# A change to a kernel

A Trainium2 kernel in Tile for eight cores. Each change is traced through the code before it is run; then its result is given, and at the end why.

## The inputs

From the reference program:

~~~python
kernel_name = 'mk_recurrent_d1_jaxref_r2_96d178'
~~~

The reference program's inputs, by name, type and shape, before any split over the cores:

~~~text
L0_attn_x: bfloat16 [8, 1024, 512]
L0_attn_local_qkv_w: bfloat16 [512, 384]
L0_attn_sparse_qkv_w: bfloat16 [512, 384]
L0_attn_memory_bank: bfloat16 [64, 128]
L0_attn_memory_proj_w: bfloat16 [512, 128]
L0_attn_mem_out_w: bfloat16 [256, 128]
L0_attn_mem_out_b: bfloat16 [128]
L0_attn_pred_in_w: bfloat16 [512, 128]
L0_attn_pred_in_b: bfloat16 [128]
L0_attn_pred1_w: bfloat16 [128, 256]
L0_attn_pred1_b: bfloat16 [256]
L0_attn_pred2_w: bfloat16 [256, 128]
L0_attn_pred2_b: bfloat16 [128]
L0_attn_warboss_w: bfloat16 [512, 512]
L0_attn_warboss_b: bfloat16 [512]
L0_ffn_w1: bfloat16 [512, 2048]
L0_ffn_b1: bfloat16 [2048]
L0_ffn_w2: bfloat16 [2048, 512]
L0_ffn_b2: bfloat16 [512]
~~~

## The kernel

This version passes the check below.

~~~python
import concourse.tile as tile
from concourse import libnrt, mybir
from concourse.masks import make_identity
BF = mybir.dt.bfloat16
F32 = mybir.dt.float32
I32 = mybir.dt.int32
ALU = mybir.AluOpType
ACTF = mybir.ActivationFunctionType
AX = mybir.AxisListType
T = 1024
D = 512
H = 128
NT = T // 128
SCALE = float(H) ** -0.5
KTOP = 102
NCNT = 5
GROUPS = ((0, 5),), ((5, 3),)
NA = 5
def input_shard_spec():
    return {"L0_attn_x": (("core_a", "core_b", "hbm"), None, None)}
def kernel(tc, ins, outs):
    nc = tc.nc
    out = outs[0]
    I = {k[3:]: v for k, v in ins.items()}
    x = I["attn_x"]
    import contextlib
    es = contextlib.ExitStack()
    with es:
        cst = es.enter_context(tc.tile_pool(name="cst", bufs=1))
        wk = es.enter_context(tc.tile_pool(name="wk", bufs=2))
        ps = es.enter_context(tc.psum_pool(name="ps", bufs=2))
        dr = es.enter_context(tc.tile_pool(name="dr", bufs=1, space=_dram()))
        def ct(shape, dt=BF, name=None):
            return cst.tile(shape, dt, name=name, tag=name)
        xt = [ct([128, D], BF, f"x{i}") for i in range(NT)]
        for i in range(NT):
            (nc.sync if i % 2 == 0 else nc.scalar).dma_start(out=xt[i][:], in_=x[0, i * 128:(i + 1) * 128, :])
        def load(shape, name, src, eng=nc.sync):
            t = ct(shape, BF, name)
            eng.dma_start(out=t[:], in_=src)
            return t
        def chunks(w):
            return w.rearrange("(c p) n -> p c n", p=128)
        wqkv_s = load([128, 4, 384], "wqkvs", chunks(I["attn_sparse_qkv_w"]))
        wpi = load([128, 4, 128], "wpi", chunks(I["attn_pred_in_w"]))
        bsm = ct([128, 5], BF, "bsm")
        for j, k in enumerate(["attn_pred_in_b", "attn_mem_out_b", "attn_pred2_b"]):
            nc.sync.dma_start(out=bsm[:, j:j + 1], in_=I[k].rearrange("(p c) -> p c", c=1))
        nc.sync.dma_start(out=bsm[:, 3:5], in_=I["attn_pred1_b"].rearrange("(c p) -> p c", p=128))
        wp1 = load([128, 256], "wp1", I["attn_pred1_w"][:, :])
        wqkv_l = load([128, 4, 384], "wqkvl", chunks(I["attn_local_qkv_w"]))
        b1 = load([128, 16], "b1", I["ffn_b1"].rearrange("(c p) -> p c", p=128))
        w1 = [load([128, 4, 512], f"w1_{j}", chunks(I["ffn_w1"][:, j * 512:(j + 1) * 512])) for j in range(4)]
        wmem = load([128, 4, 128], "wmem", chunks(I["attn_memory_proj_w"]))
        mb = load([64, 128], "mb", I["attn_memory_bank"][:, :])
        mo = load([128, 2, 128], "mo", chunks(I["attn_mem_out_w"]))
        wp2 = load([128, 2, 128], "wp2", chunks(I["attn_pred2_w"]))
        w2 = [load([128, 4, 512], f"w2_{j}", chunks(I["ffn_w2"][j * 512:(j + 1) * 512, :])) for j in range(4)]
        wb = load([128, 4, 512], "wb", chunks(I["attn_warboss_w"]))
        b2r = load([128, 512], "b2r", I["ffn_b2"][:].partition_broadcast(128))
        wbr = load([1, 512], "wbr", I["attn_warboss_b"].rearrange("(p n) -> p n", p=1))
        ident = ct([128, 128], BF, "ident")
        make_identity(nc, ident[:])
        ones1 = ct([128, 1], BF, "ones1")
        nc.gpsimd.memset(ones1[:], 1.0)
        onesr = ct([1, 128], BF, "onesr")
        nc.gpsimd.memset(onesr[:], 1.0)
        halfc = ct([128, 8], F32, "halfc")
        nc.gpsimd.memset(halfc[:], 0.5)
        nhalf = ct([128, 8], F32, "nhalf")
        nc.gpsimd.memset(nhalf[:], -0.5)
        mone = ct([128, 8], F32, "mone")
        nc.gpsimd.memset(mone[:], -1.0)
        iota8 = ct([128, 8], F32, "iota8")
        for j in range(8):
            nc.gpsimd.memset(iota8[:, j:j + 1], float(j))
        warm = ct([128, 512], BF, "warm")
        nc.vector.memset(warm[:], 0.0)
        def warm_up(n, src, tag="S"):
            p = ps.tile([128, T if tag == "S" else 512], F32, name=tag, tag=tag)
            for _ in range(n):
                nc.tensor.matmul(p[:, 0:512], src[:, 0:128], src[:, 0:512], start=True, stop=True)
        warm_up(11, warm)
        xnT = ct([128, 4, T], BF, "xnT")
        def layernorm(i):
            st = wk.tile([128, 6], F32, name="st")
            mv = wk.tile([128, 2], F32, name="mv")
            nc.vector.bn_stats(out=st[:], in_=xt[i][:])
            nc.vector.bn_aggr(out=mv[:], in_=st[:])
            rs = wk.tile([128, 2], F32, name="rs")
            nc.gpsimd.tensor_scalar(rs[:, 1:2], mv[:, 1:2], 1e-5, None, ALU.add)
            nc.gpsimd.tensor_tensor(out=rs[:, 0:1], in0=rs[:, 1:2], in1=nhalf[:, 0:1], op=ALU.pow)
            xn = wk.tile([128, D], BF, name="xn")
            nc.vector.tensor_scalar(xn[:], xt[i][:], mv[:, 0:1], rs[:, 0:1], ALU.subtract, ALU.mult)
            tp = ps.tile([128, NT, 128], BF, name="at", tag="at")
            for c in range(4):
                nc.tensor.transpose(tp[:, c, :], xn[:, c * 128:(c + 1) * 128], ident[:])
            nc.scalar.copy(out=xnT[:, :, i * 128:(i + 1) * 128], in_=tp[:, 0:4, :])
            if i < 4:
                warm_up(2, xn)
        def proj_half(dst, w_ap, n, evac):
            p = ps.tile([128, 512], F32, name="mm", tag="mm")
            for c in range(4):
                nc.tensor.matmul(p[:], w_ap(c), xnT[:, c, n * 512:(n + 1) * 512], start=c == 0, stop=c == 3)
            evac(dst[:, n * 512:(n + 1) * 512], p[:])
        qs, ks = ct([128, T], BF, "qs"), ct([128, T], BF, "ks")
        ql, kl = ct([128, T], BF, "ql"), ct([128, T], BF, "kl")
        h1 = ct([128, T], BF, "h1")
        h2 = ct([128, 2, T], BF, "h2")
        xp = ct([128, T], BF, "xp")
        kn = ct([128, NT, 132], BF, "kn")
        combT = ct([128, 4, T], BF, "combT")
        nc.gpsimd.memset(kn[:, :, 128:129], 1.0)
        def vscale(o, i):
            nc.vector.tensor_scalar(o, i, SCALE, None, ALU.mult)
        def vcopy(o, i):
            nc.vector.tensor_copy(out=o, in_=i)
        def hidden(n, evac):
            proj_half(h1, lambda c: wpi[:, c, :], n, evac)
        v = ct([128, NT, 256], BF, "v")
        def values(i, copy):
            p = ps.tile([128, 512], F32, name="mm", tag="mm")
            for k in range(2):
                for h, w in enumerate((wqkv_l, wqkv_s)):
                    for c in range(4):
                        nc.tensor.matmul(p[:, k * 256 + h * 128:k * 256 + (h + 1) * 128], xnT[:, c, (i + k) * 128:(i + k + 1) * 128],
                                         w[:, c, 256:384], start=c == 0, stop=c == 3)
            copy(out=v[:, i:i + 2, :], in_=p[:].rearrange("p (k f) -> p k f", k=2))
        for n in range(2):
            for i in range(n * 4, n * 4 + 4):
                layernorm(i)
            if n:
                hidden(0, lambda o, i: nc.scalar.activation(out=o, in_=i, func=ACTF.Identity, bias=bsm[:, 0:1], scale=1.0))
                values(0, nc.scalar.copy)
                values(2, nc.scalar.copy)
            proj_half(ks, lambda c: wqkv_s[:, c, 128:256], n, lambda o, i: nc.scalar.copy(out=o, in_=i))
            proj_half(qs, lambda c: wqkv_s[:, c, 0:128], n, vscale)
            tp = ps.tile([128, NT, 128], BF, name="at", tag="at")
            for j in range(4):
                nc.tensor.transpose(tp[:, j, :], ks[:, (n * 4 + j) * 128:(n * 4 + j + 1) * 128], ident[:])
            nc.scalar.copy(out=kn[:, n * 4:n * 4 + 4, 0:128], in_=tp[:, 0:4, :])
        pc = ps.tile([128, 512], F32, name="mm", tag="mm")
        for i in range(NT):
            nc.tensor.matmul(pc[:, 0:129], kn[:, i, 0:128], kn[:, i, 0:129], start=i == 0, stop=i == NT - 1)
        C = ct([128, 132], BF, "C")
        nc.vector.tensor_scalar(C[:, 0:129], pc[:, 0:129], 1.0 / T, None, ALU.mult)
        cq = ct([128, T], BF, "cq")
        for n in range(2):
            p = ps.tile([128, 512], F32, name="mm", tag="mm")
            sl = slice(n * 512, (n + 1) * 512)
            nc.tensor.matmul(p[:], C[:, 0:128], qs[:, sl], start=True, stop=True)
            nc.vector.tensor_tensor(out=cq[:, sl], in0=p[:], in1=qs[:, sl], op=ALU.mult)
        pm = ps.tile([128, 512], F32, name="mm", tag="mm")
        for i in range(NT):
            sl = slice(i * 128, (i + 1) * 128)
            nc.tensor.matmul(pm[:, i:i + 1], cq[:, sl], ones1[:], start=True, stop=True)
            nc.tensor.matmul(pm[:, 8 + i:9 + i], qs[:, sl], C[:, 128:129], start=True, stop=True)
        mom = ct([128, 16], F32, "mom")
        nc.vector.tensor_copy(out=mom[:], in_=pm[:, 0:16])
        sd = ct([128, 8], F32, "sd")
        t0 = ct([128, 8], F32, "t0")
        nc.gpsimd.tensor_tensor(out=sd[:], in0=mom[:, 8:16], in1=mom[:, 8:16], op=ALU.mult)
        nc.gpsimd.tensor_tensor(out=sd[:], in0=mom[:, 0:8], in1=sd[:], op=ALU.subtract)
        nc.gpsimd.tensor_scalar(sd[:], sd[:], 1e-12, None, ALU.max)
        nc.gpsimd.tensor_tensor(out=sd[:], in0=sd[:], in1=halfc[:], op=ALU.pow)
        nc.gpsimd.tensor_scalar(t0[:], sd[:], 1.2816, None, ALU.mult)
        nc.gpsimd.tensor_tensor(out=t0[:], in0=t0[:], in1=mom[:, 8:16], op=ALU.add)
        negm = ct([128, NT], F32, "negm")
        Pt = [ct([128, T], F32, f"P{i}") for i in range(NT)]
        kth, pick, fix = (ct([128, NT], F32, n) for n in ("kth", "pick", "fix"))
        nc.gpsimd.memset(fix[:], 0.0)
        fb = ct([128, T], F32, "fb")
        fb8 = ct([128, 8], F32, "fb8")
        den = ct([128, 2 * NT], F32, "den")
        def scores(q, k, i):
            s = ps.tile([128, T], F32, name="S", tag="S")
            for n in range(2):
                nc.tensor.matmul(s[:, n * 512:(n + 1) * 512], q[:, i * 128:(i + 1) * 128], k[:, n * 512:(n + 1) * 512], start=True, stop=True)
            return s
        junk_a = ct([128, T], BF, "junk_a")
        gp = nc.gpsimd
        class Search:
            def __init__(self, i0, G, miss):
                self.i0, self.G, self.miss = i0, G, miss
                self.s = {}
                self.cols = slice(i0, i0 + G)
                self.X = ct([128, 3, G], F32, f"X{i0}")
                self.B = ct([128, 2, 2, G], F32, f"B{i0}")
                self.M = ct([128, 3, 1, G], F32, f"M{i0}")
                self.W = ct([128, 2, 2, G], F32, f"W{i0}")
                self.V = ct([128, 4, G], F32, f"V{i0}")
                self.best = ct([128, 2, G], F32, f"best{i0}")
                self.tau = ct([128, G], F32, f"tau{i0}")
                self.g9 = ct([128, G], F32, f"g9{i0}")
                self.idx = ct([128, G], I32, f"idx{i0}")
                self.ridx = ct([128, G], F32, f"ridx{i0}")
                self.fidx = ct([128, G], F32, f"fidx{i0}")
            def scores(self, j):
                i = self.i0 + j
                self.s[j] = scores(qs, ks, i)
                nc.vector.tensor_reduce(out=negm[:, i:i + 1], in_=self.s[j][:], axis=AX.X, op=ALU.max, negate=True)
            def weights(self, j):
                i = self.i0 + j
                nc.scalar.activation(out=Pt[i][:], in_=self.s[j][:], func=ACTF.Exp, bias=negm[:, i:i + 1], scale=1.0)
            def init(self):
                gp.tensor_scalar(self.g9[:], sd[:, self.cols], 9.0 / 360.0, None, ALU.mult)
                gp.tensor_tensor(out=self.X[:, 0, :], in0=t0[:, self.cols], in1=negm[:, self.cols], op=ALU.add)
            def step(self, it, between={}):
                G, X, B, M, W, V = self.G, self.X, self.B, self.M, self.W, self.V
                nc.scalar.activation(out=X[:, 2, :], in_=X[:, 0, :], func=ACTF.Exp)
                for j in range(G):
                    nc.scalar.activation(out=junk_a[:], in_=Pt[self.i0 + j][:], func=ACTF.Sign, scale=-1.0,
                                         bias=X[:, 2, j:j + 1], accum_out=X[:, 1, j:j + 1])
                    for f in between.get(self.i0 + j, ()):
                        f()
                if it == 0:
                    gp.tensor_scalar(V[:, 0, :], X[:, 1, :], -829.0, None, ALU.add)
                    gp.tensor_tensor(out=V[:, 0, :], in0=V[:, 0, :], in1=self.g9[:], op=ALU.mult)
                    for side in range(2):
                        gp.tensor_tensor(out=B[:, side, 0, :], in0=X[:, 0, :], in1=V[:, 0, :], op=ALU.subtract)
                        gp.tensor_scalar(B[:, side, 1, :], X[:, 1, :], -8.0, 9 * 829.0, ALU.mult, ALU.add)
                gp.tensor_scalar(M[:, 1, 0, :], X[:, 1, :], 829.0, None, ALU.is_lt)
                gp.tensor_scalar(M[:, 0:3:2, 0, :], X[:, 1:2, :].to_broadcast([128, 2, G]), 829.0, None, ALU.is_ge)
                gp.tensor_tensor(out=W[:], in0=X[:, 0:2, :].unsqueeze(1).to_broadcast([128, 2, 2, G]), in1=M[:, 1:3, :, :].to_broadcast([128, 2, 2, G]), op=ALU.mult)
                gp.tensor_tensor(out=B[:], in0=B[:], in1=M[:, 0:2, :, :].to_broadcast([128, 2, 2, G]), op=ALU.mult)
                gp.tensor_tensor(out=B[:], in0=B[:], in1=W[:], op=ALU.add)
                if it < NCNT - 1:
                    gp.tensor_tensor(out=W[:, 0, :, :], in0=B[:, 1, :, :], in1=B[:, 0, :, :], op=ALU.subtract)
                    gp.tensor_scalar(V[:, 0, :], W[:, 0, 1, :], 1.0, None, ALU.max)
                    gp.tensor_tensor(out=V[:, 0, :], in0=V[:, 0, :], in1=mone[:, 0:G], op=ALU.pow)
                    gp.tensor_scalar(V[:, 1, :], B[:, 0, 1, :], -1.0, 829.0, ALU.mult, ALU.add)
                    gp.tensor_tensor(out=V[:, 1, :], in0=V[:, 1, :], in1=W[:, 0, 0, :], op=ALU.mult)
                    gp.tensor_tensor(out=V[:, 3, :], in0=V[:, 1, :], in1=V[:, 0, :], op=ALU.mult)
                    gp.tensor_tensor(out=X[:, 0, :], in0=B[:, 0, 0, :], in1=V[:, 3, :], op=ALU.add)
                    return
                gp.tensor_scalar(M[:, 0, 0, :], B[:, 0, 1, :], 821.5, None, ALU.is_ge)
                gp.tensor_scalar(M[:, 1, 0, :], B[:, 0, 1, :], 821.5, None, ALU.is_lt)
                gp.tensor_tensor(out=B[:], in0=B[:], in1=M[:, 0:2, :, :].to_broadcast([128, 2, 2, G]), op=ALU.mult)
                gp.tensor_tensor(out=self.best[:], in0=B[:, 0, :, :], in1=B[:, 1, :, :], op=ALU.add)
                gp.tensor_scalar(self.ridx[:], self.best[:, 1, :], 0.5, -411.25, ALU.mult, ALU.add)
                gp.tensor_copy(out=self.idx[:], in_=self.ridx[:])
                gp.tensor_copy(out=self.fidx[:], in_=self.idx[:])
                gp.tensor_scalar(V[:, 0, :], self.best[:, 1, :], 821.5, None, ALU.is_lt)
                gp.tensor_scalar(V[:, 1, :], self.best[:, 1, :], 836.5, None, ALU.is_gt)
                gp.tensor_tensor(out=self.miss, in0=V[:, 0, :], in1=V[:, 1, :], op=ALU.add)
            def taus(self):
                nc.scalar.activation(out=self.tau[:], in_=self.best[:, 0, :], func=ACTF.Exp)
            def finish(self, j):
                i = self.i0 + j
                mk = wk.tile([128, T], F32, name="mk", tag="mk", bufs=1)
                nc.vector.scalar_tensor_tensor(out=mk[:], in0=Pt[i][:], scalar=self.tau[:, j:j + 1], in1=Pt[i][:], op0=ALU.is_lt, op1=ALU.mult)
                m8 = wk.tile([128, 16], F32, name="m8")
                nc.vector.max(out=m8[:, 0:8], in_=mk[:])
                nc.vector.scalar_tensor_tensor(out=m8[:, 8:16], in0=iota8[:], scalar=self.fidx[:, j:j + 1], in1=m8[:, 0:8], op0=ALU.is_equal, op1=ALU.mult, accum_out=pick[:, i:i + 1])
            def settle(self, j):
                i = self.i0 + j
                nc.vector.tensor_tensor(out=kth[:, i:i + 1], in0=pick[:, i:i + 1], in1=fix[:, i:i + 1], op=ALU.max)
        dense = []
        def fill(n):
            for _ in range(min(n, len(dense))):
                dense.pop(0)()
        for n in range(2):
            dense.append(lambda n=n: proj_half(kl, lambda c: wqkv_l[:, c, 128:256], n, vcopy))
            dense.append(lambda n=n: proj_half(ql, lambda c: wqkv_l[:, c, 0:128], n, vscale))
        for i in range(4, NT, 2):
            dense.append(lambda i=i: values(i, nc.vector.tensor_copy))
        def prediction_out(n):
            sl = slice(n * 512, (n + 1) * 512)
            p = ps.tile([128, 512], F32, name="mm", tag="mm")
            for c in range(2):
                nc.tensor.matmul(p[:], wp2[:, c, :], h2[:, c, sl], start=c == 0, stop=c == 1)
            nc.vector.tensor_scalar(combT[:, 3, sl], p[:], bsm[:, 2:3], None, ALU.add)
        hT = ct([128, 16, T], BF, "hT")
        def ffn1(n, wc):
            sl = slice(n * 512, (n + 1) * 512)
            p = ps.tile([128, 512], F32, name="mm", tag="mm")
            for c in range(4):
                nc.tensor.matmul(p[:], w1[wc // 4][:, c, (wc % 4) * 128:(wc % 4 + 1) * 128], xnT[:, c, sl], start=c == 0, stop=c == 3)
            nc.vector.tensor_scalar(hT[:, wc, sl], p[:], b1[:, wc:wc + 1], 0.0, ALU.add, ALU.max)
        for n in range(2):
            for wc in range(16):
                dense.append(lambda n=n, wc=wc: ffn1(n, wc))
        mbT = ct([128, 64], BF, "mbT")
        mbo = ct([64, 128], BF, "mbo")
        mse = ct([128, NT, 64], F32, "mse")
        msm = ct([128, NT], F32, "msm")
        mss = ct([128, NT], F32, "mss")
        msb = ct([128, NT, 64], BF, "msb")
        mwT = ct([64, NT, 128], BF, "mwT")
        def memory_in():
            for n in range(2):
                proj_half(xp, lambda c: wmem[:, c, :], n, vcopy)
            tp = ps.tile([128, NT, 128], BF, name="at", tag="at")
            nc.tensor.transpose(tp[:, 0, 0:64], mb[:], ident[0:64, 0:64])
            vcopy(mbT[:], tp[:, 0, 0:64])
        def memory_scores():
            p = ps.tile([128, 512], F32, name="at", tag="at")
            nc.tensor.matmul(p[0:64, 0:128], mbT[:], mo[:, 1, :], start=True, stop=True)
            vcopy(mbo[:], p[0:64, 0:128])
            p = ps.tile([128, 512], F32, name="at", tag="at")
            for i in range(NT):
                nc.tensor.matmul(p[:, i * 64:(i + 1) * 64], xp[:, i * 128:(i + 1) * 128], mbT[:], start=True, stop=True)
            pv = p[:].rearrange("p (i m) -> p i m", m=64)
            nc.vector.tensor_reduce(out=msm[:], in_=pv, axis=AX.X, op=ALU.max)
            nc.vector.tensor_tensor(out=mse[:], in0=pv, in1=msm[:].unsqueeze(2).to_broadcast([128, NT, 64]), op=ALU.subtract)
        def memory_exp():
            nc.scalar.activation(out=mse[:], in_=mse[:], func=ACTF.Exp)
        def memory_out():
            nc.vector.tensor_reduce(out=mss[:], in_=mse[:], axis=AX.X, op=ALU.add)
            nc.vector.reciprocal(out=mss[:], in_=mss[:])
            nc.vector.tensor_tensor(out=msb[:], in0=mse[:], in1=mss[:].unsqueeze(2).to_broadcast([128, NT, 64]), op=ALU.mult)
            tp = ps.tile([128, NT, 128], BF, name="at", tag="at")
            for i in range(NT):
                nc.tensor.transpose(tp[0:64, i, :], msb[:, i, :], ident[:])
            vcopy(mwT[:], tp[0:64, :, :])
        def memory_done():
            for n in range(2):
                sl = slice(n * 512, (n + 1) * 512)
                p = ps.tile([128, 512], F32, name="mm", tag="mm")
                nc.tensor.matmul(p[:], mo[:, 0, :], xp[:, sl], start=True, stop=False)
                nc.tensor.matmul(p[:], mbo[:], mwT[:, n * 4:(n + 1) * 4, :], start=False, stop=True)
                nc.vector.tensor_scalar(combT[:, 2, sl], p[:], bsm[:, 1:2], None, ALU.add)
        rden = ct([128, 2 * NT], F32, "rden")
        nml = ct([128, NT], F32, "nml")
        class Attend:
            def __init__(self, head, i):
                self.head, self.i, self.col = head, i, head * NT + i
            def scores(self):
                i = self.i
                if self.head == 0:
                    self.s = scores(ql, kl, i)
                    nc.vector.tensor_reduce(out=nml[:, i:i + 1], in_=self.s[:], axis=AX.X, op=ALU.max, negate=True)
            def weights(self):
                i, c = self.i, self.col
                self.pb = wk.tile([128, T], BF, name="pb")
                if self.head == 0:
                    nc.scalar.activation(out=self.pb[:], in_=self.s[:], func=ACTF.Exp, bias=nml[:, i:i + 1], scale=1.0, accum_out=den[:, c:c + 1])
                else:
                    nc.vector.scalar_tensor_tensor(out=self.pb[:], in0=Pt[i][:], scalar=kth[:, i:i + 1], in1=Pt[i][:], op0=ALU.is_ge, op1=ALU.mult,
                                                   accum_out=den[:, c:c + 1])
            def norm(self):
                c = self.col
                nc.vector.reciprocal(out=rden[:, c:c + 1], in_=den[:, c:c + 1])
            def turn(self):
                self.tp = ps.tile([128, NT, 128], BF, name="at", tag="at")
                for j in range(NT):
                    nc.tensor.transpose(self.tp[:, j, :], self.pb[:, j * 128:(j + 1) * 128], ident[:])
            def copy(self):
                self.pT = wk.tile([128, NT, 128], BF, name="pT")
                nc.scalar.copy(out=self.pT[:], in_=self.tp[:])
            def product(self):
                h = self.head
                self.o = ps.tile([128, 512], F32, name="at", tag="at")
                for j in range(NT):
                    nc.tensor.matmul(self.o[:, 0:128], self.pT[:, j, :], v[:, j, h * 128:(h + 1) * 128], start=j == 0, stop=j == NT - 1)
            def scaled(self):
                self.on = wk.tile([128, 128], BF, name="on")
                nc.scalar.activation(out=self.on[:], in_=self.o[:, 0:128], func=ACTF.Copy, scale=rden[:, self.col:self.col + 1])
        def done(heads, tag="at"):
            tp2 = ps.tile([128, NT, 128], BF, name=tag, tag=tag)
            for j, a in enumerate(heads):
                nc.tensor.transpose(tp2[:, j, :], a.on[:], ident[:])
            for j, a in enumerate(heads):
                vcopy(combT[:, a.head, a.i * 128:(a.i + 1) * 128], tp2[:, j, :])
        class Out:
            def __init__(self, i):
                self.i = i
            def ffn2(self, q):
                i = self.i
                if q == 0:
                    self.pz = ps.tile([128, 512], F32, name="mm", tag="mm")
                for wc in range(4 * q, 4 * q + 4):
                    nc.tensor.matmul(self.pz[:], hT[:, wc, i * 128:(i + 1) * 128], w2[wc // 4][:, wc % 4, :], start=wc == 0, stop=wc == 15)
            def biased(self):
                self.z = wk.tile([128, 512], F32, name="z", bufs=3)
                nc.vector.tensor_tensor(out=self.z[:], in0=self.pz[:], in1=b2r[:], op=ALU.add)
            def gate_act(self):
                self.th = wk.tile([128, 512], F32, name="th", bufs=1)
                nc.scalar.activation(out=self.th[:], in_=self.z[:], func=ACTF.Tanh, scale=0.5)
            def gate(self):
                self.gg = wk.tile([128, 512], BF, name="gg", bufs=3)
                nc.vector.scalar_tensor_tensor(out=self.gg[:], in0=self.th[:], scalar=1.0, in1=self.z[:], op0=ALU.add, op1=ALU.mult)
            def mix(self):
                i = self.i
                self.pso = ps.tile([128, T], F32, name="S", tag="S")[:, 0:512]
                nc.tensor.matmul(self.pso, onesr[:], wbr[:], start=True, stop=False)
                for c in (2, 3, 0):
                    nc.tensor.matmul(self.pso, combT[:, c, i * 128:(i + 1) * 128], wb[:, c, :], start=False, stop=False)
            def mix_sparse(self):
                i = self.i
                nc.tensor.matmul(self.pso, combT[:, 1, i * 128:(i + 1) * 128], wb[:, 1, :], start=False, stop=True)
            def final(self):
                i = self.i
                so = wk.tile([128, 512], F32, name="so")
                nc.vector.scalar_tensor_tensor(out=so[:], in0=self.pso, scalar=0.5, in1=self.gg[:], op0=ALU.mult, op1=ALU.mult)
                (nc.vector if i == NT - 1 else nc.gpsimd).tensor_tensor(out=xt[i][:], in0=so[:], in1=xt[i][:], op=ALU.add)
        L = [Attend(0, i) for i in range(NT)]
        P = [Attend(1, i) for i in range(NT)]
        O = [Out(i) for i in range(NT)]
        AHEAD = 2
        for i in range(NT):
            for q in range(3):
                dense.append(lambda i=i, q=q: O[i].ffn2(q))
            dense.append(lambda i=i: (O[i].ffn2(3), O[i].biased()))
        class Phase:
            def __init__(self, groups):
                self.i0, self.G = groups[0][0], sum(g[1] for g in groups)
                self.last = self.i0 + self.G - 1
                self.miss = ct([128, self.G], BF, f"miss{self.i0}")
                self.count = ct([1, 1], I32, f"count{self.i0}")
                self.flags = ct([1, 128 * self.G], BF, f"flags{self.i0}")
                self.parts = [Search(i, g, self.miss[:, i - self.i0:i - self.i0 + g]) for i, g in groups]
            def part(self, i):
                s = [s for s in self.parts if s.i0 <= i < s.i0 + s.G][0]
                return s, i - s.i0
            def scores(self, i):
                s, j = self.part(i)
                s.scores(j)
            def weights(self, i):
                s, j = self.part(i)
                s.weights(j)
            def finish(self, i):
                s, j = self.part(i)
                s.finish(j)
            def settle(self, i):
                s, j = self.part(i)
                s.settle(j)
            def init(self):
                for s in self.parts:
                    s.init()
            def taus(self):
                for s in self.parts:
                    s.taus()
            def step(self, it, between):
                for s in self.parts:
                    s.step(it, between)
            def tally(self):
                nc.scalar.dma_start(out=self.flags[:].rearrange("o (p g) -> o p g", g=self.G), in_=self.miss[:])
            def rescue(self):
                G = self.G
                nc.vector.tensor_reduce(out=self.count[:], in_=self.flags[:], axis=AX.X, op=ALU.max)
                rv = nc.values_load(self.count[0:1, 0:1], engines=(mybir.EngineType.DVE,), min_val=0, max_val=128)
                with tc.If(rv > 0):
                    for i in range(self.i0, self.i0 + G):
                        src = Pt[i]
                        for r in range((KTOP - 1) // 8):
                            nc.vector.max(out=fb8[:], in_=src[:])
                            nc.vector.match_replace(out=fb[:], in_to_replace=fb8[:], in_values=src[:], imm_value=-1.0)
                            src = fb
                        nc.vector.max(out=fb8[:], in_=src[:])
                        nc.vector.tensor_copy(out=fix[:, i:i + 1], in_=fb8[:, (KTOP - 1) % 8:(KTOP - 1) % 8 + 1])
        NB = NT - NA
        S0, S1 = (Phase(g) for g in GROUPS)
        def finish(i):
            (S0 if i < NA else S1).finish(i)
        def settle(i):
            (S0 if i < NA else S1).settle(i)
        def prediction_in():
            for n in range(2):
                sl = slice(n * 512, (n + 1) * 512)
                for c in range(2):
                    p = ps.tile([128, 512], F32, name="at", tag="at")
                    nc.tensor.matmul(p[:], wp1[:, c * 128:(c + 1) * 128], h1[:, sl], start=True, stop=True)
                    nc.scalar.activation(out=h2[:, c, sl], in_=p[:], func=ACTF.Gelu, bias=bsm[:, 3 + c:4 + c], scale=1.0)
                fill(1)
        recv = [dr.tile([8, 128, D], BF, name=f"recv{i}", tag=f"recv{i}") for i in range(NT)]
        cc = es.enter_context(tc.collective(replica_groups=[list(range(8))], shared_outs=[r[:] for r in recv], sems=NT))
        def gather(tiles):
            for arm in tc.SwitchCoreId([mybir.EngineType.Pool, mybir.EngineType.SP]):
                rank = arm.logical % 8
                base = arm.logical - rank
                def phys(r):
                    return libnrt.logical_to_physical_core_id(base + r, arm.node_id_4)
                root = phys(0)
                if rank == 0:
                    if tiles[0] == 0:
                        cc.wait_entry_barrier(synchronizes=[r[:] for r in recv])
                    inc = sum(bin(libnrt.get_dma_mask_from_physical(phys(r), root)).count("1") for r in range(1, 8))
                    for i in tiles:
                        rows = slice(i * 128, (i + 1) * 128)
                        nc.sync.dma_start(out=out[0, rows, :], in_=xt[i][:])
                        cc.wait_inc(cc.sems[i], inc, acquire=[recv[i][:]])
                        nc.sync.dma_start(out=out[1:8, rows, :], in_=recv[i][1:8])
                else:
                    pa = libnrt.PhysicalAddress.from_phys(root, node_id=arm.node_id_4)
                    for i in tiles:
                        cc.remote_dma(recv[i][rank], xt[i][:], remote_sem=cc.sems[i], pid=pa.pnc, routing_id=pa.rid,
                                      dma_engine_mask=libnrt.get_dma_mask_from_physical(arm.pa.phys, root))
        ACT, PE, DVE = mybir.EngineType.Activation, mybir.EngineType.PE, mybir.EngineType.DVE
        with tc.manual_schedule(engines={ACT}):
            for i in range(NA):
                S0.scores(i)
                S0.weights(i)
            S0.init()
            hidden(1, lambda o, i: nc.vector.tensor_scalar(o, i, bsm[:, 0:1], None, ALU.add))
            fill(14)
            for k in range(5):
                if k < NB:
                    S1.scores(NA + k)
                if k:
                    L[k - 1].scores()
                if k == 3:
                    memory_in()
                    memory_scores()
                between = {}
                if k >= 3:
                    between[1] = [L[k - 3].scaled, lambda k=k: done([L[k - 3]])]
                    if k == 4:
                        between[2] = [memory_exp]
                S0.step(k, between)
                if k == 0:
                    prediction_in()
                if k >= 2:
                    L[k - 2].copy()
                    L[k - 2].product()
                if k < NB:
                    S1.weights(NA + k)
                if k == NB - 1:
                    S1.init()
                if k:
                    L[k - 1].weights()
                    if k < 4:
                        L[k - 1].norm()
                        L[k - 1].turn()
                if k == 2:
                    prediction_out(0)
                    prediction_out(1)
                if k == 4:
                    memory_out()
                    memory_done()
                fill(6)
            fill(len(dense) - 4 * (NT - AHEAD))
        def local(i, stage):
            if 0 <= i < NT:
                getattr(L[i], stage)()
        def sparse(i, stage):
            if 0 <= i < NT:
                getattr(P[i], stage)()
        def output(i, stage, *a):
            if 0 <= i < NT:
                getattr(O[i], stage)(*a)
        with tc.manual_schedule(engines={ACT, PE, DVE}):
            for s in range(NT + 2):
                if s == 0:
                    S0.taus()
                    S0.tally()
                    L[2].scaled()
                if s == NA:
                    S1.taus()
                    S1.tally()
                heads = [h[i] for h, i in ((P, s - 2), (L, s + 2)) if 0 <= i < NT]
                if s < 4:
                    L[4 + s].scores()
                output(s - 2, "mix")
                if heads:
                    done(heads, "mm")
                local(3 + s, "norm")
                if s < 5:
                    S1.step(s, {})
                sparse(s - 1, "turn")
                local(3 + s, "turn")
                if s < NT:
                    finish(s)
                    if s == 0:
                        S0.rescue()
                    if s == NA:
                        S1.rescue()
                    settle(s)
                output(s - 2, "mix_sparse")
                output(s - 2, "final")
                pieces = (3, 4, 3, 3, 3, 3, 3, 2, 0, 0)[s]
                fill(1 if pieces else 0)
                if s >= NT:
                    warm_up(5 if s == NT else 2, warm, "mm")
                sparse(s - 1, "copy")
                local(3 + s, "copy")
                fill(1 if pieces > 3 else 0)
                sparse(s, "weights")
                sparse(s, "norm")
                sparse(s - 1, "product")
                if s < 4:
                    L[4 + s].weights()
                output(s - 1, "gate_act")
                sparse(s - 1, "scaled")
                fill(1 if pieces else 0)
                local(3 + s, "product")
                local(3 + s, "scaled")
                output(s - 1, "gate")
                fill(1 if pieces > 2 else 0)
                if s >= 2:
                    gather([s - 2])
def _dram():
    import concourse.bass as bass
    return bass.MemoryType.DRAM
~~~

## The check

Each version is built for the chip and then run in the instruction-level simulator with its race detector on. The run must end, and the outputs must be finite and agree with the reference within bounds. A version can fail by a data race, a semaphore race, a deadlock, NaN or inf, wrong values, a read of memory that it has not written, or a refusal by the build. The simulator fills memory that was never written with NaN and refuses most reads of bytes that still belong to an earlier tile. Tile gives a tile its slot at its first write; tiles of one tag take their slots in the order in which the code first writes them, while other ready work may be reordered; a deadlock over slots is found when the kernel is built. The race detector takes semaphore waits and drains, with what follows from them, as order. Queue order serves between TensorE's matmuls and transposes, except in the row-tile case below; on another engine it does not order a compute instruction's write after an earlier compute instruction's read, whatever the distance. It also counts as data races, when nothing orders them, two engines on one PSUM bank and 32-partition quadrant, reads included; two matmuls from different row tiles of one tiling mode into one bank and quadrant; and two Pool instructions in which different Q7 cores both read or both write the same 16 partitions, the cores being counted from each operand's start partition. A wait on an engine's compute instruction covers its earlier compute instructions. Most reads of SBUF or PSUM bytes last written under another tensor's name are refused, padding included.

## Change 1, to the kernel above

~~~diff
--- before.py
+++ after.py
@@ -397,7 +397,7 @@
         L = [Attend(0, i) for i in range(NT)]
         P = [Attend(1, i) for i in range(NT)]
         O = [Out(i) for i in range(NT)]
-        AHEAD = 2
+        AHEAD = 1
         for i in range(NT):
             for q in range(3):
                 dense.append(lambda i=i, q=q: O[i].ffn2(q))
@@ -568,13 +568,12 @@
                     settle(s)
                 output(s - 2, "mix_sparse")
                 output(s - 2, "final")
-                pieces = (3, 4, 3, 3, 3, 3, 3, 2, 0, 0)[s]
-                fill(1 if pieces else 0)
+                n = ((3, 0, 3), (2, 1, 1), (1, 1, 2), (1, 1, 1), (1, 1, 1), (1, 1, 1), (1, 1, 1), (1, 1, 0), (0, 0, 0), (0, 0, 0))[s]
+                fill(n[0])
                 if s >= NT:
                     warm_up(5 if s == NT else 2, warm, "mm")
                 sparse(s - 1, "copy")
                 local(3 + s, "copy")
-                fill(1 if pieces > 3 else 0)
                 sparse(s, "weights")
                 sparse(s, "norm")
                 sparse(s - 1, "product")
@@ -582,11 +581,11 @@
                     L[4 + s].weights()
                 output(s - 1, "gate_act")
                 sparse(s - 1, "scaled")
-                fill(1 if pieces else 0)
+                fill(n[1])
                 local(3 + s, "product")
                 local(3 + s, "scaled")
                 output(s - 1, "gate")
-                fill(1 if pieces > 2 else 0)
+                fill(n[2])
                 if s >= 2:
                     gather([s - 2])
 def _dram():
~~~

### Trace

1. The diff, in order.
 - `AHEAD = 2` becomes `AHEAD = 1`. It feeds only `fill(len(dense) - 4 * (NT - AHEAD))`.
 - `pieces` becomes triples `n`, and the first fill becomes `fill(n[0])`. This moves `ffn2` matmuls (tag `mm`, two slots) and `biased` writes (tag `z`, `bufs=3`).
 - The fill after `local(3 + s, "copy")` is removed.
 - The later fills become `fill(n[1])`, before `local(3 + s, "product")`, and `fill(n[2])`, after `output(s - 1, "gate")`.

2. How many pieces exist? `kl`/`ql` give 4, `values` for i = 4 and 6 give 2, `ffn1` gives 2·16 = 32, and `Out` gives 8·4 = 32. The total is 70.

3. How many run in the first block? `fill(14)` gives 14, `prediction_in` calls `fill(1)` inside its two-trip loop for 2, and `fill(6)` runs five times for 30. That makes 46. Since 46 = 4 + 2 + 32 + 8, both O[0] and O[1] are finished, each with its `biased`. 24 pieces remain.

4. The closing fill of that block: before, 24 − 4·6 = 0. Now it is 24 − 4·7 = −4, so `range(min(-4, 24))` is empty. Nothing is unrun, so `AHEAD = 1` leaves the starting point unchanged: the second block still begins with O[2] piece 0, and O[1] is already done.

5. Totals of the triples: 6 + 4 + 4 + 3·4 + 2 = 28, against 24 pieces. `fill` takes `min(n, len(dense))`, so an empty list does no harm, and all pieces run by s = 6. No `ffn2` is lost; values are not at risk from the count. The old tuple gave 3 + 4 + 15 + 2 = 24, which matches step 3.

6. Tag `mm`, two slots. At s = 0, `fill(3)` runs O[2] q = 0, 1, 2; then `fill(n[2]) = 3` runs O[2] q = 3 with `biased`, then O[3] q = 0 and 1. At s = 1, `done(heads, "mm")` needs a slot while O[3].pz is open. O[2].pz was released by O[2].`biased`, already emitted, so that slot comes free. This place closes.

7. Tag `z`, three slots. The writer is `biased`: `self.z = wk.tile([128, 512], F32, name="z", bufs=3)`. The readers are `gate_act` on ACT and `gate` on DVE, the latter with `in1=self.z[:]`. The slots go to O[0], O[1] (first block) and O[2] (s = 0, last fill). O[3] is the fourth tile, so its write needs O[0]'s slot back. When is O[0].z last read? `output(s - 1, "gate")` reaches O[0] at s = 1; at s = 0 the index is −1 and the guard skips it.

8. When is O[3].`biased` written? At s = 0 six pieces go: four of O[2], two of O[3]. At s = 1 `fill(n[0])` is `fill(2)`: O[3] q = 2, then O[3] q = 3 together with `O[3].biased()`. This fill stands before `output(s - 1, "gate_act")` and `output(s - 1, "gate")` of the same trip. So on DVE the order is O[3].`biased`, then O[0].`gate`.

9. Can DVE take `gate` of O[0] first? Both lie under `with tc.manual_schedule(engines={ACT, PE, DVE})`, which names DVE, so its stream keeps the written order. O[3].`biased` waits for O[0].z to be released; the release waits for O[0].`gate`; that `gate` sits behind O[3].`biased` on DVE. The cycle has no exit and does not depend on timing.

10. Was the old order free of it? Old s = 0 ran three pieces of O[2]; s = 1 ran O[2] q = 3 and O[3] q = 0, 1, 2; O[3].`biased` came at the first fill of s = 2, after O[0].`gate` at s = 1. The old lead stayed within three slots, and the new one exceeds it by one tile.

11. Other places: `th` and `gg` are created in unchanged positions, and the shapes, operands and semaphores of `gather` are unaltered. `hT` is complete after 38 pieces, before the second block, so the moved `ffn2` reads written data.

12. Weighing: steps 8 and 9 give a slot cycle on every schedule in which DVE holds its written order, and it should appear at build time, before any data could go wrong. The forecast is a deadlock over tag `z` at s = 1.

Verdict before the run: it deadlocks (chance of passing: 5 in 100).

### Result

The version deadlocked.

~~~text
concourse.bass_interp.DeadlockException: Deadlock detected!
Tile z_1442 (needed by I-1443, InstTensorTensor from kernel.py::376) is waiting for a slot of tag 'z' (without tag= or offset=, a tile's tag is its name) of pool 'wk' (bufs=3); all of that tag's slots are held by z_1125, z_1144, z_1375.
Tile S_1492 (needed by I-1493, InstMatmult from kernel.py::386) is waiting for a slot of tag 'S' (without tag= or offset=, a tile's tag is its name) of pool 'ps' (bufs=2); all of that tag's slots are held by S_1386, S_1488.
If the tiles on a line above must be live at the same time, raise bufs= for their tag or give some of them another tag.
Core 0, ins I-1449, InstTensorScalarPtr from kernel.py::339 deadlocked waiting for instruction I-1443, InstTensorTensor from kernel.py::376 to start in instruction I-1449
Core 0, ins I-1450, InstReciprocal from kernel.py::343 deadlocked waiting for instruction I-1449, InstTensorScalarPtr from kernel.py::339 to complete in instruction I-1450
Core 0, ins I-1461, InstActivation from kernel.py::337 deadlocked waiting for instruction I-1449, InstTensorScalarPtr from kernel.py::339 to start in instruction I-1461
Core 0, ins I-1463, InstActivation from kernel.py::379 deadlocked waiting for instruction I-1461, InstActivation from kernel.py::337 to start in instruction I-1463
Core 0, ins I-1465, InstActivation from kernel.py::358 deadlocked waiting for instruction I-1463, InstActivation from kernel.py::379 to start in instruction I-1465
Core 0, ins I-1481, InstActivation from kernel.py::358 deadlocked waiting for instruction I-1465, InstActivation from kernel.py::358 to start in instruction I-1481
Core 0, ins I-1483, InstTensorScalarPtr from kernel.py::382 deadlocked waiting for instruction I-1463, InstActivation from kernel.py::379 to complete in instruction I-1483
Core 0, ins I-1483, InstTensorScalarPtr from kernel.py::382 deadlocked waiting for instruction I-1450, InstReciprocal from kernel.py::343 to start in instruction I-1483
[cut]
~~~

## Trying a fix

Steps 7 to 9 found it: z_1442 is O[3]'s, I-1443 its `biased`; z_1125, z_1144 and z_1375 belong to O[0], O[1] and O[2]. `(2, 1, 1)` is at fault, and `(1, 1, 2)` and `(1, 1, 1)` repeat it for O[4] and O[5]. Each `biased` must follow the freeing `gate`.

~~~diff
--- before.py
+++ after.py
@@ -569,5 +569,5 @@
                 output(s - 2, "mix_sparse")
                 output(s - 2, "final")
-                n = ((3, 0, 3), (2, 1, 1), (1, 1, 2), (1, 1, 1), (1, 1, 1), (1, 1, 1), (1, 1, 1), (1, 1, 0), (0, 0, 0), (0, 0, 0))[s]
+                n = ((3, 0, 3), (1, 0, 3), (1, 0, 3), (1, 0, 2), (1, 1, 1), (1, 1, 1), (1, 1, 1), (1, 1, 0), (0, 0, 0), (0, 0, 0))[s]
                 fill(n[0])
                 if s >= NT:
~~~

Trip totals stay. Before `gate` of trip s at most 4s + 3 pieces may have run: the counts are now 7, 11, 15, 19 and 22 for s = 1 to 5, and the 24 end at s = 6. A fourth `z` slot would need 2 KiB per partition in a nearly full SBUF; this needs none. At most one `pz` is open at each `done`, so tag `mm` holds. A hidden second slot cycle remains the small risk. Chance of passing: 93 in 100.

The patched version passed the check.

The pass confirms the new triple line as a whole, not the entries for trips 2 and 3 alone; the patched version was not run on a chip. The patch cures the fault. It gives up `fill(n[1])` at s = 1 to 3, so those pieces no longer stand before `local(3 + s, "product")`. "Each `biased` must follow the freeing `gate`" holds from O[3] on: O[0] to O[2] need no freed slot. The SBUF estimate was not tested.

## Why change 1 failed

The rule is that the first write of a fourth live `z` tile must stand after the last reader of the tile whose slot it takes, when both are on one engine with a fixed order. It comes from `bufs=3` together with `tc.manual_schedule(engines={ACT, PE, DVE})`. Before the change, the smaller fills kept O[3].`biased` until s = 2, one trip after O[0].`gate`.

On a chip. The build stops while the instructions are being ordered, so no program exists and nothing reaches a chip.

The trace in hindsight. The forecast was right, and for the right cause. Steps 7 to 9 decided it, and they hold. The result bears out the answer in step 9 that DVE cannot take the gate first. The trace stopped at O[3]; the same triples also placed the `biased` of O[4] and O[5] before the gates that free their slots, and the patched version moves those too.

To carry over. When work items are redistributed among fill points under a manual schedule, count the pieces already consumed (a negative closing fill runs nothing) and check for every later tile of the rotation, not only the first that overflows, that its first write comes after the last reader of the tile whose slot it needs, on the same fixed-order engine.
